# AdaLN attention, then two windowed-attention and gated-MLP layers

A Trainium2 kernel in raw Bass, and a series of changes to it. Each change is traced through the code, then its result is given.

Every engine runs the same loop over two batches, cut into phases that `phase_end` closes with a barrier on `bar`. In the attention phase 16 heads run as eight pairs: projections use PSUM banks 0 to 3, and value, maximum, sum and output tiles pass through a two-bank ring on banks 6 and 7, counted by `ring_full` (tensor engine) and `ring_free` (Vector engine). Each of the two local layers walks 16 windows of 128 tokens: `project_qk` fills banks 4 and 5, the Scalar engine squares them into `qk_sq`, the Vector engine sums, rotates and normalises, and `turn_qk` transposes the result back into the same banks. The Pool engine supplies the inverse norms and scales the probabilities. All order between engines, and much of it within one engine, comes from semaphore counts, most of which grow by a fixed amount per window, head or batch.

## The inputs

The reference program's inputs, by name, type and shape:

~~~text
L0_attn_x: float32 [2, 2048, 256]
L0_attn_Wq: float32 [256, 1024]
L0_attn_bq: float32 [1024]
L0_attn_Wk: float32 [256, 1024]
L0_attn_bk: float32 [1024]
L0_attn_Wv: float32 [256, 1024]
L0_attn_bv: float32 [1024]
L0_attn_Wo: float32 [1024, 256]
L0_attn_bo: float32 [256]
L0_ffn_wqkv: float32 [2, 256, 1536]
L0_ffn_q_scale: float32 [2, 64]
L0_ffn_k_scale: float32 [2, 64]
L0_ffn_wo: float32 [2, 512, 256]
L0_ffn_ln_g: float32 [2, 256]
L0_ffn_ln_b: float32 [2, 256]
L0_ffn_w1: float32 [2, 256, 1364]
L0_ffn_b1: float32 [2, 1364]
L0_ffn_w2: float32 [2, 682, 256]
L0_ffn_b2: float32 [2, 256]
L0_c: float32 [2, 256]
L0_wmod: float32 [256, 1536]
~~~

## The kernel

This version passes the check below. Parts that the changes do not touch are left out, as marked.

~~~python
from contextlib import ExitStack
import numpy as np
import concourse.bass as bass
from concourse import mybir
F32 = mybir.dt.float32
F32R = mybir.dt.float32r
BF16 = mybir.dt.bfloat16
ALU = mybir.AluOpType
ACT = mybir.ActivationFunctionType
AX_X = mybir.AxisListType.X
P = 128
B, N, D = 2, 2048, 256
HALVES = D // P
T = 512
CHUNKS = N // T
EPS = 1e-5
HEADS, DH = 16, 64
PAIRS = HEADS // 2
KT = N // P
CP = CHUNKS // 2
STEPS = CP * KT
PRING = 4
SUM_DVE = (3, 7, 12)
SUM_POOL = tuple(k for k in range(KT) if k not in SUM_DVE)
JOIN = -1
POOL_SEQ = SUM_POOL[1:-1] + (JOIN,) + SUM_POOL[-1:]
POOL_OPS = len(POOL_SEQ)
DVE_OPS = len(SUM_DVE)
QK_ITEMS, V_ITEMS = CHUNKS, 4
V_TILES = KT // V_ITEMS
WO_ITEMS = CHUNKS * HALVES
RING_MAX = KT * CHUNKS
RING_PAIR = 2 * (RING_MAX + 1 + CP) + V_ITEMS + WO_ITEMS
RING_PRO = V_ITEMS + RING_MAX + 1
ATT_SCALE = 1.0 / np.sqrt(np.float32(DH))
LAYERS, LHEADS, WIN = 2, 8, 128
INNER = LHEADS * DH
LPAIRS = LHEADS // 2
WINDOWS = N // WIN
ITEMS = 2
IH = LHEADS // ITEMS
HID = int(D * 4 * 2 / 3)
HID_TILES = [(o, min(P, HID - o)) for o in range(0, HID, P)]
HT = len(HID_TILES)
HID_LAST = HID_TILES[-1][1]
HID_COLS = HID + HT * P
QK_SCALE = 8.0
MASKED = -1.0e30
# ... lines 49 to 71 left out
def adaln_block(nc, x, Wq, bq, Wk, bk, Wv, bv, Wo, bo, wqkv, q_scale, k_scale, wo, ln_g, ln_b, w1, b1, w2, b2,
            c_in, wmod, eye, rot, masks, out):
    ctx = ExitStack()
    with ctx, nc.allow_non_contiguous_dma(reason="small per-feature vectors, a feature a partition"):
        def sb(name, shape, dt=F32, at=ctx):
            return at.enter_context(nc.sbuf_tensor(name, shape, dt))
        def sem(name):
            return ctx.enter_context(nc.semaphore(name))
# ... lines 80 to 168 left out
        psum = ctx.enter_context(nc.psum_tensor("psum", [P, 8, T], F32))
        QK_B, V_B, OL_B, NORM_AT = 4, 6, 7, 3
        S_BANK, O_BANK, M_BANK = 0, 4, 6
# ... lines 172 to 204 left out
        GROUPS = STEPS // 2
        SUM0_GROUP = (KT + 5) // 2
        def max_places(outs):
            weight = [4] * (GROUPS - 1) + [0]
            weight[0] = 0
            weight[SUM0_GROUP + 1:SUM0_GROUP + 3] = [0, 2]
            for g in outs:
                weight[g] = 3
            return [-(-RING_MAX * sum(weight[:g + 1]) // sum(weight)) for g in range(GROUPS)]
# ... lines 214 to 243 left out
        IN_RING = ("max", "turn", "sum", "out", "proj_v")
# ... lines 245 to 254 left out
        FIRST, MIDDLE, LAST = 0, 1, 2
        PLAN = [pair_plan(True, False), pair_plan(False, False), pair_plan(False, True)]
        VALUES_READ = RING_PRO - WO_ITEMS - 1
        def place(which, hh, kind):
            return [r for k, _, r in PLAN[which][hh] if k == kind][-1]
        def head_index(b, hp, hh):
            return b * HEADS + hp * 2 + hh
        def ring_base(b, hp):
            return b * (RING_PAIR * PAIRS) + hp * RING_PAIR
        OFF_S, OFF_POOL, OFF_DVE, OFF_RING = STEPS, CP * POOL_OPS, CP * DVE_OPS, RING_PAIR
        def pool_used(kt):
            return 1 if kt == SUM_POOL[0] else POOL_SEQ.index(kt) + 1
        def phase_end(eng, b, phase):
            eng.drain().then_inc(bar, 1)
            eng.wait_ge(bar, b * (5 * PH) + 5 * (phase + 1))
            eng.sem_inc(bar_left, 1)
        LW_L = 16 * 10
        LW_B = LW_L * (1 + LAYERS)
        LN_B = CHUNKS * (2 + LAYERS)
        def ln_mean(pe, n, src):
            pe.wait_ge(ln_c, n + 1)
            for h in range(HALVES):
                mm = pe.matmul(psum[:, 0, :], ones_ln[:], src(h), start=(h == 0), stop=(h == HALVES - 1))
            mm.then_inc(ln_mu, 1)
        def ln_variance(pe, n, par):
            pe.wait_ge(ln_sq, n + 1)
            pe.wait_ge(ln_sd, n + 1)
            for h in range(HALVES):
                mm = pe.matmul(psum[:, 1, :], ones_ln[:], lns[par][:, h, :], start=(h == 0), stop=(h == HALVES - 1))
            mm.then_inc(ln_var, 1)
        def ln_square(act, n, par):
            act.wait_ge(ln_c, n + 2)
            act.wait_ge(ln_var, n + 1)
            act.activation(lns[par][:], lnc[par][:], ACT.Square).then_inc(ln_sq, 1)
        def ln_deviation(act, n, par):
            act.wait_ge(ln_var, n + 3)
            act.wait_ge(ln_done, n + 1)
            act.activation(lnr[par][:], psum[:, 1, :], ACT.Sqrt, bias=epst[:, 0:1]).then_inc(ln_sd, 1)
        def ln_centre(dve, n, par, src):
            dve.wait_ge(ln_mu, n + 1)
            dve.wait_ge(ln_done, n + 1)
            for h in range(HALVES):
                op = dve.tensor_tensor(lnc[par][:, h, :], src(h), psum[:, 0, :], ALU.subtract)
            op.then_inc(ln_c, 1)
        def ln_inverse(dve, n, par):
            dve.wait_ge(ln_sd, n + 2)
            dve.wait_ge(ln_sq, n + 1)
            dve.reciprocal(lnr[par][:], lnr[par][:]).then_inc(ln_r, 1)
        def ln_gain(dve, n, par, gain):
            dve.wait_ge(ln_r, n * 3 + 1)
            for h in range(HALVES):
                dve.scalar_tensor_tensor(lnc[par][:, h, :], lnc[par][:, h, :], gain(h), lnr[par][:],
                                         ALU.mult, ALU.mult).then_inc(ln_r, 1)
            dve.wait_ge(ln_r, n * 3 + 3)
        def ln_scale(dve, n, par, dst, gain, shift):
            ln_inverse(dve, n, par)
            ln_gain(dve, n, par, gain)
            for h in range(HALVES):
                op = dve.tensor_scalar(dst(h), lnc[par][:, h, :], shift(h), None, ALU.add)
            op.then_inc(ln_done, 1)
        def xt(c):
            return lambda h: xT[:, h, c * T:(c + 1) * T]
        def ln_pe(pe, n0):
            ln_mean(pe, n0, xt(0))
            for c in range(CHUNKS):
                if c + 1 < CHUNKS:
                    ln_mean(pe, n0 + c + 1, xt(c + 1))
                ln_variance(pe, n0 + c, c % 2)
        def ln_act(act, n0):
            ln_square(act, n0, 0)
            for c in range(CHUNKS):
                if c + 1 < CHUNKS:
                    ln_square(act, n0 + c + 1, (c + 1) % 2)
                ln_deviation(act, n0 + c, c % 2)
        def ln_dve(dve, n0, dst, gain, shift):
            ln_centre(dve, n0, 0, xt(0))
            for c in range(CHUNKS):
                if c + 1 < CHUNKS:
                    ln_centre(dve, n0 + c + 1, (c + 1) % 2, xt(c + 1))
                ln_scale(dve, n0 + c, c % 2, dst(c), gain, shift)
        def layer_index(b, l):
            return b * LAYERS + l
        def columns(t0, size, shifted=0):
            start = t0 + (1 - shifted)
            return slice(start, start + size) if isinstance(start, int) else bass.ds(start, size)
        def windows(eng, prologue, body):
            prologue()
            for par in range(2):
                body(0, par, par == 1, True, True)
            with eng.Fori(1, WINDOWS // 2 - 1) as i:
                for par in range(2):
                    body(i, par, True, True, True)
            for par in range(2):
                body(WINDOWS // 2 - 1, par, True, par == 0, False)
        def mlp(eng, prologue, chunk):
            prologue()
            with eng.Fori(0, CHUNKS // 2 - 1) as i:
                for par in range(2):
                    chunk(i, par, True)
            for par in range(2):
                chunk(CHUNKS // 2 - 1, par, par == 0)
        @block.sync
        def _(sp):
            for dst, src in ((identf[:], eye), (bo_t[:], bo.rearrange("(m p) -> p m", p=P)),
                             (bv_t[:], bv.rearrange("(m p) -> p m", p=P)),
                             (csil[:, 0, :], c_in[:, 0:P].rearrange("b p -> p b")),
                             (csil[:, 1, :], c_in[:, P:D].rearrange("b p -> p b")),
                             (wmod_sb, wmod.rearrange("(h p) n -> p h n", p=P)),
                             ):
                sp.dma_start(dst, src).then_inc(ld, 16)
            sp.dma_start(prob[0][:].rearrange("p (m n) -> p m n", n=D), Wo[0:4 * P, :].rearrange("(m p) n -> p m n", p=P)).then_inc(ld, 16)
            sp.dma_start(prob[1][:].rearrange("p (m n) -> p m n", n=D), Wo[4 * P:8 * P, :].rearrange("(m p) n -> p m n", p=P)).then_inc(ld, 16)
            sp.wait_ge(su_d, 8)
            sp.sem_inc(mrow, 16)
            with sp.Fori(0, B) as b:
                for t in range(KT):
                    if t >= 4:
                        sp.wait_ge(tp_full, b * KT + (t - 4) + 1)
                    sp.dma_start(tok[t % 4][:], x[bass.ds(b, 1), t * P:(t + 1) * P, :].rearrange("o p d -> (o p) d")).then_inc(x_in[t % 4], 16)
                phase_end(sp, b, PH_LOAD)
                phase_end(sp, b, PH_LN1)
                def load_head(hexpr, s):
                    cols = slice(hexpr * DH, hexpr * DH + DH) if isinstance(hexpr, int) else bass.ds(hexpr * DH, DH)
                    for w, lo in ((Wq, 0), (Wk, DH)):
                        sp.dma_start(wqk_h[s][:, :, lo:lo + DH], w[:, cols].rearrange("(h p) n -> p h n", p=P)).then_inc(w_in[s], 16)
                    sp.dma_start(bqk_h[s][0:DH, :], bq[cols].rearrange("(p o) -> p o", o=1)).then_inc(w_in[s], 16)
                    sp.dma_start(bqk_h[s][DH:P, :], bk[cols].rearrange("(p o) -> p o", o=1)).then_inc(w_in[s], 16)
                def load_wo(hp):
                    sp.dma_start(wo_p[:], Wo[bass.ds(hp * P, P), :]).then_inc(wo_in, 16)
                def load_wv(hp):
                    cols = slice(hp * P, hp * P + P) if isinstance(hp, int) else bass.ds(hp * P, P)
                    sp.dma_start(wv_p[:], Wv[:, cols].rearrange("(h p) n -> p h n", p=P)).then_inc(wv_in, 16)
                def store_max(b, hp, at, s):
                    sp.wait_ge(ring_free, OFF_RING + 2 + ring_base(b, hp) + at + 1)
                    sp.dma_start(qlm[s][DH:DH + 1, :].bitcast(F32).rearrange("o (t p) -> o t p", p=P),
                                 nmx[:].bitcast(F32)).then_inc(mrow, 16)
                def free_head(b, hp, hh):
                    sp.wait_ge(pj_dup, head_index(b, hp, hh) * QK_ITEMS + QK_ITEMS)
                    sp.wait_ge(pj_dve, head_index(b, hp, hh) * QK_ITEMS + QK_ITEMS)
                def pair(b, hp, which):
                    if which != LAST:
                        sp.wait_ge(ring_full, OFF_RING + ring_base(b, hp) + VALUES_READ)
                        load_wv(hp + 1)
                        for hh in range(2):
                            free_head(b, hp, hh)
                            load_head(hp * 2 + 2 + hh, hh)
                    if which != FIRST:
                        sp.wait_ge(ring_full, OFF_RING + ring_base(b, hp) + place(which, 0, "out") + 1)
                    load_wo(hp)
                    store_max(b, hp, place(which, 0, "turn"), 1)
# ... lines 405 to 418 left out
                def load_attention(l):
                    at_l = slice(l, l + 1) if isinstance(l, int) else bass.ds(l, 1)
                    sp.dma_start(rot_l[:], rot.rearrange("(w p) t d -> p w t d", p=P)).then_inc(lw_in, 16)
                    for h in range(HALVES):
                        sp.dma_start(wqkv_l[:, h, :], wqkv[at_l, h * P:(h + 1) * P, :].rearrange("o p n -> (o p) n")).then_inc(lw_in, 16)
                    sp.dma_start(wo_l[:], wo[at_l].rearrange("o (k p) n -> p (o k) n", p=P)).then_inc(lw_in, 16)
                    for j, v in ((0, q_scale), (2, k_scale)):
                        row = v[at_l, :]
                        sp.dma_start(scales[:, j, :], row.broadcast_to([P, DH])).then_inc(lw_in, 16)
                        for o in range(2):
                            sp.dma_start(scales[:, j + 1, o * 32:(o + 1) * 32], row[:, (1 - o) * 32:(2 - o) * 32].broadcast_to([P, 32])).then_inc(lw_in, 16)
                def load_mlp(l):
                    at_l = bass.ds(l, 1)
# ... lines 432 to 436 left out
                    for dst, src in ((vec_g, ln_g), (vec_b, ln_b), (vec_b2, b2)):
                        sp.dma_start(dst[:], src[at_l, :].rearrange("o (h p) -> p (o h)", p=P)).then_inc(l1_in, 16)
                    for j in range(2):
                        sp.dma_start(vec_b1[:, j, 0:HT - 1], b1[at_l, j * HID:j * HID + full].rearrange("o (k p) -> p (o k)", p=P)).then_inc(l1_in, 16)
# ... lines 441 to 456 left out
        def _(pool):
# ... lines 458 to 465 left out
            with pool.Fori(0, B) as b:
                phase_end(pool, b, PH_LOAD)
                phase_end(pool, b, PH_LN1)
                def head_sums(G):
                    for cp in range(CP):
                        for i, kt in enumerate(POOL_SEQ):
                            n = G * (CP * POOL_OPS) + OFF_POOL + cp * POOL_OPS + i
                            pool.wait_ge(pool_sum, n)
                            if kt == JOIN:
                                pool.wait_ge(dve_sum, G * (CP * DVE_OPS) + OFF_DVE + (cp + 1) * DVE_OPS)
                                pool.tensor_tensor(acc_p[cp][:], acc_p[cp][:], acc_d[cp][:], ALU.add).then_inc(pool_sum, 1)
                                continue
                            pool.wait_ge(exp_done, G * STEPS + cp * KT + kt + 1)
                            first = acc_p[cp] if i else prob[SUM_POOL[0] % PRING]
                            pool.tensor_tensor(acc_p[cp][:], first[:], prob[kt % PRING][:], ALU.add).then_inc(pool_sum, 1)
                with pool.Fori(0, PAIRS) as hp:
                    for hh in range(2):
                        head_sums(head_index(b, hp, hh))
                phase_end(pool, b, PH_ATT)
                phase_end(pool, b, PH_LN2)
                with pool.Fori(0, LAYERS) as l:
                    n0 = layer_index(b, l) * WINDOWS
                    def inverse_norm(n):
                        pool.wait_ge(ss_done, n * 2 + 2)
                        pool.tensor_tensor(rnorm[:], ssc[:], minus_half[:, 0:1].broadcast_to([P, 2 * LHEADS]), ALU.pow).then_inc(rn_done, 1)
                    def scale_probs(n, it):
                        pool.wait_ge(lrcp_done, n * ITEMS + it + 1)
                        hs = slice(it * IH, (it + 1) * IH)
                        pool.tensor_tensor(lp[:, hs, :], lp[:, hs, :], lrcp[:, hs].unsqueeze(2).broadcast_to([P, IH, 2 * WIN]), ALU.mult).then_inc(lp_done, 1)
                    def pool_prologue():
                        inverse_norm(n0)
                        inverse_norm(n0 + 1)
                    def pool_window(i, par, before, next1, next2):
                        n = n0 + i * 2 + par
                        scale_probs(n, 0)
                        scale_probs(n, 1)
                        if next2:
                            inverse_norm(n + 2)
                    windows(pool, pool_prologue, pool_window)
                    pool.wait_ge(w_hi, layer_index(b, l) * 2 + 1)
                    pool.tensor_tensor(w1_low[:, :, 0:2 * HID], w1_l[:, :, 0:2 * HID], w1_h[:, :, 0:2 * HID], ALU.subtract).then_inc(w_lo, 1)
                    pool.wait_ge(w_hi, layer_index(b, l) * 2 + 2)
                    pool.tensor_tensor(w2_low[:, 0:HT - 1, :], w2_l[:, 0:HT - 1, :], w2_h[:, 0:HT - 1, :], ALU.subtract).then_inc(w_lo, 1)
                    pool.wait_ge(w_lo, layer_index(b, l) * 3 + 2)
                    pool.tensor_tensor(w2_low[0:HID_LAST, HT - 1, :], w2_l[0:HID_LAST, HT - 1, :], w2_h[0:HID_LAST, HT - 1, :], ALU.subtract).then_inc(w_lo, 1)
                    phase_end(pool, b, PH_L0 + l * 2)
                    def gated_low(k, t, size):
                        pool.wait_ge(ug_hi, k + 1)
                        pool.wait_ge(ug_lo, k + 2)
                        pool.tensor_tensor(ug_l[t % 3][0:size, :], uf[t % 2][0:size, :], ug_h[t % 3][0:size, :], ALU.subtract).then_inc(ug_lo, 1)
                    with pool.Fori(0, CHUNKS) as c:
# ... lines 517 to 521 left out
        def _(act):
# ... lines 523 to 526 left out
            with act.Fori(0, B) as b:
# ... lines 528 to 534 left out
                def project(G, s):
                    for i in range(QK_ITEMS):
                        cols = slice(i * T, (i + 1) * T)
                        ps = psum[:, S_BANK + i % 4, :]
                        act.wait_ge(pj_full, G * QK_ITEMS + i + 1)
                        act.activation(qhh[s][0:DH, cols], ps[0:DH], ACT.Identity, bias=bqk_h[s][0:DH, 0:1])
                        act.activation(klh[s][DH:P, cols], ps[DH:P], ACT.Identity, bias=bqk_h[s][DH:P, 0:1]).then_inc(pj_hi, 1)
                        act.wait_ge(pj_hi, G * QK_ITEMS + i + 1)
                        act.activation(qhh[s][DH:P, cols], qhh[s][0:DH, cols], ACT.Copy).then_inc(pj_dup, 1)
                def exps(G):
                    for t in range(STEPS):
# ... lines 546 to 566 left out
                with act.Fori(0, LAYERS) as l:
                    n0 = layer_index(b, l) * WINDOWS
                    def square(n):
                        act.wait_ge(qk_full, n + 1)
                        act.activation(qk_sq[:], psum[:, QK_B:QK_B + 2, :].rearrange("p a n -> p (a n)"), ACT.Square).then_inc(sq_done, 1)
                    def read_turned(n, par):
                        act.wait_ge(qkT_full, n + 1)
                        qT = psum[:, QK_B, :].rearrange("p (m n) -> p m n", n=WIN)
                        act.activation(q_even[0:DH], qT[0:DH], ACT.Copy)
                        act.activation(q_odd[DH:P], qT[DH:P], ACT.Copy)
                        act.activation(k_l[:, :, par, :], psum[:, QK_B + 1, :].rearrange("p (m n) -> p m n", n=WIN), ACT.Copy).then_inc(qkT_read, 1)
                    def read_values(n, par):
                        act.wait_ge(vl_full, n + 1)
                        act.activation(v_l[par][:], psum[:, V_B, :], ACT.Copy).then_inc(vl_read, 1)
# ... lines 581 to 587 left out
                    def read_probs(n, it):
                        act.wait_ge(lpT_full, n * ITEMS + it + 1)
                        act.activation(lpT[:, it * IH:(it + 1) * IH].rearrange("p h s n -> p (h s n)"),
                                       psum[:, 2 * it:2 * it + 2, :].rearrange("p a n -> p (a n)"), ACT.Copy).then_inc(lpT_read, 1)
# ... lines 592 to 598 left out
                    def act_prologue():
                        square(n0)
                        read_values(n0, 0)
                        read_turned(n0, 0)
                        square(n0 + 1)
# ... lines 604 to 622 left out
                    def act_norm(c, par):
                        ln_square(act, q0 + c, par)
                        ln_deviation(act, q0 + c, par)
# ... lines 626 to 642 left out
        def _(dve):
# ... lines 644 to 661 left out
            with dve.Fori(0, B) as b:
# ... lines 663 to 666 left out
                dve.wait_ge(mod_ok, b * 2 + 1)
                dve.tensor_tensor(gabo[:], modb[:, 4:6], bo_all[:], ALU.mult).then_inc(mod_ok, 1)
                dve.wait_ge(mod_ok, b * 2 + 2)
                ln_dve(dve, b * LN_B, lambda c: lambda h: hT[:, h, c * T:(c + 1) * T],
# ... lines 671 to 674 left out
                def proj_qk(G, s, i):
                    cols = slice(i * T, (i + 1) * T)
                    ps = psum[:, S_BANK + i % 4, :]
                    dve.wait_ge(pj_hi, G * QK_ITEMS + i + 1)
                    dve.tensor_copy(kh1[s][0:DH, cols], klh[s][DH:P, cols])
                    dve.scalar_tensor_tensor(qlm[s][0:DH, cols], ps[0:DH], bqk_h[s][0:DH, 0:1], qhh[s][0:DH, cols], ALU.add, ALU.subtract)
                    dve.scalar_tensor_tensor(klh[s][0:DH, cols], ps[DH:P], bqk_h[s][DH:P, 0:1], klh[s][DH:P, cols], ALU.add, ALU.subtract).then_inc(pj_dve, 1)
                def ring_wait(rb, i):
                    dve.wait_ge(ring_full, OFF_RING + rb + i + 1)
                    return psum[:, M_BANK + i % 2, :]
                def proj_v(rb, r, i):
                    ps = ring_wait(rb, r)
                    dve.tensor_copy(vv[:, i * V_TILES:(i + 1) * V_TILES, :], ps.rearrange("p (t d) -> p t d", d=P)).then_inc(ring_free, 1)
                def max_tile(rb, i, j):
                    ps = ring_wait(rb, i)
                    dve.tensor_reduce(mx4[:, j // CHUNKS, j % CHUNKS:j % CHUNKS + 1], ps, AX_X, ALU.max).then_inc(ring_free, 1)
                def max_all(rb, r):
                    dve.wait_ge(ring_free, OFF_RING + 2 + rb + r)
                    dve.tensor_reduce(mx1[:], mx4[:], AX_X, ALU.max).then_inc(mx_red, 1)
                def max_neg(G, rb, r):
                    ps = ring_wait(rb, r)
                    dve.wait_ge(mrow, G * 16 + 16)
                    dve.tensor_scalar(nmx[:], ps[0:KT, 0:P], -1.0, None, ALU.mult).then_inc(ring_free, 1)
                def add_sum(G, cp, j):
                    kt = SUM_DVE[j]
                    dve.wait_ge(exp_done, G * STEPS + cp * KT + kt + 1)
                    if j:
                        dve.wait_ge(dve_sum, G * (CP * DVE_OPS) + OFF_DVE + cp * DVE_OPS + j)
                        dve.tensor_tensor(acc_d[cp][:], acc_d[cp][:], prob[kt % PRING][:], ALU.add).then_inc(dve_sum, 1)
                    else:
                        dve.tensor_copy(acc_d[cp][:], prob[kt % PRING][:]).then_inc(dve_sum, 1)
                def normalise(G, rb, i, hh, cp):
                    ps = ring_wait(rb, i)
                    dve.reciprocal(rcp[:], ps).then_inc(ring_free, 1)
                    dve.wait_ge(ring_free, OFF_RING + 2 + rb + i + 1)
                    dve.wait_ge(pv_done, G * STEPS + OFF_S + (cp + 1) * KT)
                    for j in range(2):
# ... lines 712 to 715 left out
                def out_tile(rb, i, j):
                    ps = ring_wait(rb, i)
                    c, m = divmod(j, HALVES)
                    xs = xT[:, m, c * T:(c + 1) * T]
                    dve.scalar_tensor_tensor(xs, ps, modb[:, 4 + m:5 + m], xs, ALU.mult, ALU.add).then_inc(ring_free, 1)
                def head(b, hp, hh, plan):
                    G, rb, s = head_index(b, hp, hh), ring_base(b, hp), hh
# ... lines 723 to 735 left out
                        elif kind == "proj_qk":
                            proj_qk(G + 2, s, j)
                        elif kind == "proj_v":
                            proj_v(rb, r, j)
                        elif kind == "out":
                            out_tile(rb, r, j)
                for i in range(QK_ITEMS):
                    proj_qk(head_index(b, 0, 0), 0, i)
                for i in range(V_ITEMS):
                    proj_v(ring_base(b, 0), i, i)
                for i in range(QK_ITEMS):
                    proj_qk(head_index(b, 0, 1), 1, i)
                for j in range(RING_MAX):
                    max_tile(ring_base(b, 0), V_ITEMS + j, j)
                max_all(ring_base(b, 0), RING_PRO - 1)
                max_neg(head_index(b, 0, 0), ring_base(b, 0), RING_PRO - 1)
                for hh in range(2):
                    head(b, 0, hh, PLAN[FIRST][hh])
                with dve.Fori(1, PAIRS - 1) as hp:
                    for hh in range(2):
                        head(b, hp, hh, PLAN[MIDDLE][hh])
                for hh in range(2):
                    head(b, PAIRS - 1, hh, PLAN[LAST][hh])
                phase_end(dve, b, PH_ATT)
                ln_dve(dve, b * LN_B + CHUNKS, lambda c: lambda h: xf[:, h, columns(c * T, T)],
                       lambda h: modb[:, 8 + h:9 + h], lambda h: modb[:, 6 + h:7 + h])
# ... lines 762 to 764 left out
                for z in (xf[:, :, 0:1], x1[:, :, 0:1], q_even[DH:P], q_odd[0:DH],
                          w1_h[:, :, 2 * HID:].bitcast(F32), w1_low[:, :, 2 * HID:].bitcast(F32)):
                    dve.memset(z, 0.0)
                dve.tensor_copy(identb[:], identf[:]).then_inc(msk_ok, 1)
                phase_end(dve, b, PH_LN2)
                with dve.Fori(0, LAYERS) as l:
                    n0 = layer_index(b, l) * WINDOWS
                    def window_input(n, w, par):
                        for h in range(HALVES):
                            op = dve.tensor_scalar(hc[par][:, h, :], xf[:, h, columns(w * WIN, WIN, shifted=h)], 1.0, None, ALU.mult)
                        op.then_inc(hc_ok, 1)
                    def rotate_start(n, w):
                        dve.wait_ge(sq_done, n + 1)
                        dve.tensor_reduce(ssq[:], qk_sq[:].rearrange("p (h d) -> p h d", d=DH), AX_X, ALU.add).then_inc(ss_done, 1)
                        dve.wait_ge(ss_done, n * 2 + 1)
                        dve.tensor_scalar(ssc[:], ssq[:], 1e-24, None, ALU.max).then_inc(ss_done, 1)
                        at = bass.ds(w, 1) if not isinstance(w, int) else slice(w, w + 1)
                        qk = psum[:, QK_B:QK_B + 2, :].rearrange("p a (h d) -> p a h d", d=DH)
                        u = qk_u[:].rearrange("p (a h d) -> p a h d", a=2, d=DH)
                        v = qk_w[:].rearrange("p (a h d) -> p a h d", a=2, d=DH)
                        tab = rot_l[:, at].rearrange("p o (a t) d -> p (o a) t d", a=2)
                        for a in range(2):
                            dve.tensor_tensor(u[:, a], qk[:, a], tab[:, a, 0:1, :].broadcast_to([P, LHEADS, DH]), ALU.mult)
                            for o in range(2):
                                dst, src = slice(o * 32, (o + 1) * 32), slice((1 - o) * 32, (2 - o) * 32)
                                op = dve.tensor_tensor(v[:, a, :, dst], qk[:, a, :, src],
                                                       tab[:, a, 1:2, dst].broadcast_to([P, LHEADS, 32]), ALU.mult)
                        op.then_inc(ru_done, 1)
                    def rotate_add(n):
                        dve.wait_ge(ru_done, n * 2 + 1)
                        dve.tensor_tensor(qk_u[:], qk_u[:], qk_w[:], ALU.add).then_inc(ru_done, 1)
                    def rotate_norm(n):
                        dve.wait_ge(ru_done, n * 2 + 2)
                        dve.wait_ge(rn_done, n + 1)
                        dve.tensor_tensor(qk_w[:].rearrange("p (h d) -> p h d", d=DH), qk_u[:].rearrange("p (h d) -> p h d", d=DH),
                                          rnorm[:].unsqueeze(2).broadcast_to([P, 2 * LHEADS, DH]), ALU.mult).then_inc(rot_done, 1)
                    def item_max(n, it):
                        hs = slice(it * IH, (it + 1) * IH)
                        dve.wait_ge(ls_full, n * ITEMS + it + 1)
                        dve.tensor_reduce(lmax[:, hs], psum[:, 2 * it:2 * it + 2, :].rearrange("p a (h k) -> p (a h) k", k=2 * WIN), AX_X, ALU.max).then_inc(lmx_done, 1)
                        dve.wait_ge(lmx_done, n * ITEMS + it + 1)
                        dve.tensor_scalar(lneg[:, hs], lmax[:, hs], -QK_SCALE, None, ALU.mult).then_inc(lneg_done, 1)
                    def item_rcp(n, it):
                        hs = slice(it * IH, (it + 1) * IH)
                        dve.wait_ge(lexp_done, n * ITEMS + it + 1)
                        dve.reciprocal(lrcp[:, hs], lsum[:, hs]).then_inc(lrcp_done, 1)
                    def dve_prologue():
                        window_input(n0, 0, 0)
                        window_input(n0 + 1, 1, 1)
                        dve.memset(k_l[:, :, 1, :], 0.0)
                        dve.memset(v_l[1][:], 0.0).then_inc(zp_ok, 1)
                        dve.wait_ge(lw_in, b * LW_B + (l + 1) * LW_L)
                        dve.tensor_tensor(rot_l[:].rearrange("p w t d -> p w (t d)"), rot_l[:].rearrange("p w t d -> p w (t d)"),
                                          scales[:].rearrange("p t d -> p (t d)").unsqueeze(1).broadcast_to([P, WINDOWS, 4 * DH]), ALU.mult).then_inc(rot_ok, 1)
                        dve.wait_ge(rot_ok, layer_index(b, l) + 1)
                        rotate_start(n0, 0)
                        rotate_add(n0)
                        rotate_norm(n0)
                        rotate_start(n0 + 1, 1)
                    def residual(n, w):
                        dve.wait_ge(lo_full, n + 1)
                        cols = columns(w * WIN, WIN)
                        dve.tensor_tensor(x1[:, :, cols], xf[:, :, cols], psum[:, OL_B, 0:HALVES * WIN].rearrange("p (h n) -> p h n", n=WIN), ALU.add).then_inc(lo_read, 1)
                    def dve_window(i, par, before, next1, next2):
                        w = i * 2 + par
                        n = n0 + w
                        item_max(n, 0)
                        if next1:
                            rotate_add(n + 1)
                        item_max(n, 1)
                        item_rcp(n, 0)
                        if next1:
                            rotate_norm(n + 1)
                        if before:
                            residual(n - 1, w - 1)
                        item_rcp(n, 1)
                        if next2:
                            dve.wait_ge(vl_full, n + 1)
                            window_input(n + 2, w + 2, par)
                            rotate_start(n + 2, w + 2)
                        if not next1:
                            residual(n, w)
                    windows(dve, dve_prologue, dve_window)
                    phase_end(dve, b, PH_L0 + l * 2)
                    m0, q0 = layer_index(b, l) * CHUNKS, b * LN_B + 2 * CHUNKS + l * CHUNKS
                    dve.wait_ge(l1_in, (layer_index(b, l) + 1) * (16 * 11))
                    def gain(h):
                        return vec_g[:, h:h + 1]
                    def shift(h):
                        return vec_b[:, h:h + 1]
                    def shifted_src(c):
                        return lambda h: x1[:, h, columns(c * T, T, shifted=h)]
# ... lines 857 to 864 left out
                    def dve_mlp_prologue():
                        ln_centre(dve, q0, 0, shifted_src(0))
                        ln_inverse(dve, q0, 0)
                        ln_gain(dve, q0, 0, gain)
                        split_norm(m0, q0, 0)
                    def dve_chunk(i, par, has_next):
                        c = i * 2 + par
                        m = m0 + c
                        for t, (o, size) in enumerate(HID_TILES):
# ... lines 874 to 878 left out
                            dve.scalar_tensor_tensor(uf[t % 2][0:size, :], psum[0:size, 2 + t % 2, :], vec_b1[0:size, 0, t:t + 1], gl[t % 2][0:size, :],
                                                     ALU.add, ALU.mult).then_inc(ug_done, 1)
                            if has_next and t == NORM_AT:
                                ln_inverse(dve, q0 + c + 1, 1 - par)
# ... lines 883 to 901 left out
        def _(pe):
# ... lines 903 to 913 left out
            pe.wait_ge(cst, 2)
            pe.wait_ge(su_d, 8)
            pe.sem_inc(ring_full, OFF_RING)
            pe.sem_inc(pv_done, OFF_S)
            pe.sem_inc(ln_var, 2)
            pe.sem_inc(down_done, 3)
            with pe.Fori(0, B) as b:
# ... lines 921 to 930 left out
                def ring_slot(rb, r):
                    pe.wait_ge(ring_free, OFF_RING + rb + r + 1)
                    return psum[:, M_BANK + r % 2, :]
                def proj_qk(G, s, i, use):
                    if i == 0:
                        pe.wait_ge(w_in[s], 64 * use)
                    for h in range(HALVES):
                        mm = pe.matmul(psum[:, S_BANK + i, :], wqk_h[s][:, h, :], hT[:, h, i * T:(i + 1) * T],
                                       start=(h == 0), stop=(h == HALVES - 1))
                    mm.then_inc(pj_full, 1)
                def proj_v(rb, r, i, use):
                    ps = ring_slot(rb, r)
                    if i == 0:
                        pe.wait_ge(wv_in, 16 * use)
                    for t in range(V_TILES):
                        tt = i * V_TILES + t
                        for h in range(HALVES):
                            mm = pe.matmul(ps[:, t * P:(t + 1) * P], hT[:, h, tt * P:(tt + 1) * P], wv_p[:, h, :],
                                           start=(h == 0), stop=(h == HALVES - 1))
                    mm.then_inc(ring_full, 1)
                def max_tile(rb, r, s, j):
                    qt, c = divmod(j, CHUNKS)
                    ps = ring_slot(rb, r)
                    pe.matmul(ps, qhh[s][0:DH, qt * P:(qt + 1) * P], kh1[s][0:DH, c * T:(c + 1) * T],
                              start=True, stop=True).then_inc(ring_full, 1)
                def turn(G, rb, r):
                    ps = ring_slot(rb, r)
                    pe.wait_ge(mx_red, G + 1)
                    pe.transpose(ps[0:KT, 0:P], mx1[:], identf[:]).then_inc(ring_full, 1)
                def projected(G, items):
                    pe.wait_ge(pj_dup, G * QK_ITEMS + items)
                    pe.wait_ge(pj_dve, G * QK_ITEMS + items)
                def scores(G, s, t):
                    cp, kt = divmod(t, KT)
# ... lines 965 to 973 left out
                def values(G, rb, s, t):
                    cp, kt = divmod(t, KT)
                    if s == 0 and t == 0:
                        pe.wait_ge(ring_free, OFF_RING + 2 + rb + VALUES_READ)
                    pe.wait_ge(exp_done, G * STEPS + t + 1)
                    if kt == 0:
# ... lines 980 to 984 left out
                def sums(G, rb, r, cp):
                    ps = ring_slot(rb, r)
                    pe.wait_ge(pool_sum, G * (CP * POOL_OPS) + OFF_POOL + (cp + 1) * POOL_OPS)
                    for j in range(2):
                        mm = pe.matmul(ps[j * DH:(j + 1) * DH], ones[:], acc_p[cp][:, j * T:(j + 1) * T], start=True, stop=True)
                    mm.then_inc(ring_full, 1)
                def out_tile(G, rb, r, j, use):
                    c, m = divmod(j, HALVES)
                    ps = ring_slot(rb, r)
                    if j == 0:
                        pe.wait_ge(wo_in, 16 * use)
                        pe.wait_ge(o_free, G * CP + CP + CP)
                    pe.matmul(ps, wo_p[:, m * P:(m + 1) * P], oT[:, c * T:(c + 1) * T], start=True, stop=True).then_inc(ring_full, 1)
                def head(b, hp, hh, which):
                    G, rb, s = head_index(b, hp, hh), ring_base(b, hp), hh
# ... lines 1000 to 1020 left out
                        elif kind == "out":
                            if tail:
                                out_tile(G, rb, r, j, b * PAIRS + hp + 1)
                            else:
                                out_tile(G - 1, rb, r, j, b * PAIRS + hp)
                for i in range(QK_ITEMS):
                    proj_qk(head_index(b, 0, 0), 0, i, b * PAIRS + 1)
                for i in range(V_ITEMS):
                    proj_v(ring_base(b, 0), i, i, b * PAIRS + 1)
                projected(head_index(b, 0, 0), QK_ITEMS)
                for i in range(QK_ITEMS):
                    proj_qk(head_index(b, 0, 1), 1, i, b * PAIRS + 1)
                for j in range(RING_MAX):
                    max_tile(ring_base(b, 0), V_ITEMS + j, 0, j)
                turn(head_index(b, 0, 0), ring_base(b, 0), RING_PRO - 1)
                pe.sem_inc(bar_left, 1)
                for hh in range(2):
                    head(b, 0, hh, FIRST)
                with pe.Fori(1, PAIRS - 1) as hp:
                    for hh in range(2):
                        head(b, hp, hh, MIDDLE)
                for hh in range(2):
                    head(b, PAIRS - 1, hh, LAST)
                phase_end(pe, b, PH_ATT)
                ln_pe(pe, b * LN_B + CHUNKS)
                phase_end(pe, b, PH_LN2)
                with pe.Fori(0, LAYERS) as l:
# ... lines 1048 to 1050 left out
                    def project_qk(n, par):
                        pe.wait_ge(hc_ok, n + 1)
                        pe.wait_ge(qkT_read, n + 1)
                        for a in range(2):
                            for h in range(HALVES):
                                mm = pe.matmul(psum[:, QK_B + a, :], hc[par][:, h, :], wqkv_l[:, h, a * INNER:(a + 1) * INNER],
                                               start=(h == 0), stop=(h == HALVES - 1))
                        mm.then_inc(qk_full, 1)
                    def project_v(n, par):
                        pe.wait_ge(vl_read, n + 1)
                        for h in range(HALVES):
                            mm = pe.matmul(psum[:, V_B, :], hc[par][:, h, :], wqkv_l[:, h, 2 * INNER:3 * INNER],
                                           start=(h == 0), stop=(h == HALVES - 1))
                        mm.then_inc(vl_full, 1)
                    def turn_qk(n):
                        pe.wait_ge(rot_done, n + 1)
                        for a in range(2):
                            for p in range(LPAIRS):
                                mm = pe.transpose(psum[:, QK_B + a, p * WIN:(p + 1) * WIN], qk_w[:, a * INNER + p * P:a * INNER + (p + 1) * P], identf[:])
                        mm.then_inc(qkT_full, 1)
# ... lines 1071 to 1113 left out
                    def pe_prologue():
                        project_qk(n0, 0)
                        project_v(n0, 0)
                        turn_qk(n0)
                        project_qk(n0 + 1, 1)
                        pe.wait_ge(zp_ok, layer_index(b, l) + 1)
# ... lines 1120 to 1140 left out
                    def shifted_src(c):
                        return lambda h: x1[:, h, columns(c * T, T, shifted=h)]
                    def pe_mlp_prologue():
                        ln_mean(pe, q0, shifted_src(0))
                        ln_variance(pe, q0, 0)
# ... lines 1146 to 1169 left out
                    def pe_mlp_prologue():
                        ln_mean(pe, q0, shifted_src(0))
                        ln_variance(pe, q0, 0)
                        pe.wait_ge(w_lo, (layer_index(b, l) + 1) * 3)
                        up(m0, q0, 0, 0)
# ... lines 1175 to 1199 left out
_INS = ["L0_attn_x", "L0_attn_Wq", "L0_attn_bq", "L0_attn_Wk", "L0_attn_bk", "L0_attn_Wv", "L0_attn_bv", "L0_attn_Wo",
        "L0_attn_bo", "L0_ffn_wqkv", "L0_ffn_q_scale", "L0_ffn_k_scale", "L0_ffn_wo", "L0_ffn_ln_g", "L0_ffn_ln_b",
        "L0_ffn_w1", "L0_ffn_b1", "L0_ffn_w2", "L0_ffn_b2", "L0_c", "L0_wmod"]
def kernel(**inputs):
# ... lines 1204 to 1208 left out
    args = [nc.dram_tensor(n, a.shape, mybir.dt.from_np(a.dtype), kind="ExternalInput").ap() for n, a in arrays.items()]
    out = nc.dram_tensor("out", (B, N, D), F32, kind="ExternalOutput").ap()
# ... lines 1211 to 1214 left out
~~~

## The check

Each version is built for the chip and then run in the instruction-level simulator with its race detector on. The run must end, and the outputs must be finite and agree with the reference within bounds. A version can fail by a data race (a PSUM bank conflict among them), a semaphore race, a deadlock, NaN or inf, wrong values, a read of memory that it has not written, or a refusal by the build. The simulator fills memory that was never written with NaN and refuses most reads of bytes that still belong to an earlier tile.

## Change 1, to the kernel above

~~~diff
--- before.py
+++ after.py
@@ -364,7 +364,6 @@
                 sp.dma_start(dst, src).then_inc(ld, 16)
             sp.dma_start(prob[0][:].rearrange("p (m n) -> p m n", n=D), Wo[0:4 * P, :].rearrange("(m p) n -> p m n", p=P)).then_inc(ld, 16)
             sp.dma_start(prob[1][:].rearrange("p (m n) -> p m n", n=D), Wo[4 * P:8 * P, :].rearrange("(m p) n -> p m n", p=P)).then_inc(ld, 16)
-            sp.wait_ge(su_d, 8)
             sp.sem_inc(mrow, 16)
             with sp.Fori(0, B) as b:
                 for t in range(KT):
@@ -745,8 +744,9 @@
                     proj_v(ring_base(b, 0), i, i)
                 for i in range(QK_ITEMS):
                     proj_qk(head_index(b, 0, 1), 1, i)
-                for j in range(RING_MAX):
-                    max_tile(ring_base(b, 0), V_ITEMS + j, j)
+                for qt in range(KT):
+                    dve.wait_ge(ring_full, OFF_RING + ring_base(b, 0) + V_ITEMS + (qt + 1) * CHUNKS)
+                    dve.tensor_reduce(mx4[:, qt, :], psum[:, 4 * (qt % 2):4 * (qt % 2) + 4, :], AX_X, ALU.max).then_inc(ring_free, CHUNKS)
                 max_all(ring_base(b, 0), RING_PRO - 1)
                 max_neg(head_index(b, 0, 0), ring_base(b, 0), RING_PRO - 1)
                 for hh in range(2):
@@ -774,10 +774,7 @@
                             op = dve.tensor_scalar(hc[par][:, h, :], xf[:, h, columns(w * WIN, WIN, shifted=h)], 1.0, None, ALU.mult)
                         op.then_inc(hc_ok, 1)
                     def rotate_start(n, w):
-                        dve.wait_ge(sq_done, n + 1)
-                        dve.tensor_reduce(ssq[:], qk_sq[:].rearrange("p (h d) -> p h d", d=DH), AX_X, ALU.add).then_inc(ss_done, 1)
-                        dve.wait_ge(ss_done, n * 2 + 1)
-                        dve.tensor_scalar(ssc[:], ssq[:], 1e-24, None, ALU.max).then_inc(ss_done, 1)
+                        dve.wait_ge(qk_full, n + 1)
                         at = bass.ds(w, 1) if not isinstance(w, int) else slice(w, w + 1)
                         qk = psum[:, QK_B:QK_B + 2, :].rearrange("p a (h d) -> p a h d", d=DH)
                         u = qk_u[:].rearrange("p (a h d) -> p a h d", a=2, d=DH)
@@ -790,6 +787,10 @@
                                 op = dve.tensor_tensor(v[:, a, :, dst], qk[:, a, :, src],
                                                        tab[:, a, 1:2, dst].broadcast_to([P, LHEADS, 32]), ALU.mult)
                         op.then_inc(ru_done, 1)
+                        dve.wait_ge(sq_done, n + 1)
+                        dve.tensor_reduce(ssq[:], qk_sq[:].rearrange("p (h d) -> p h d", d=DH), AX_X, ALU.add).then_inc(ss_done, 1)
+                        dve.wait_ge(ss_done, n * 2 + 1)
+                        dve.tensor_scalar(ssc[:], ssq[:], 1e-24, None, ALU.max).then_inc(ss_done, 1)
                     def rotate_add(n):
                         dve.wait_ge(ru_done, n * 2 + 1)
                         dve.tensor_tensor(qk_u[:], qk_u[:], qk_w[:], ALU.add).then_inc(ru_done, 1)
@@ -1030,8 +1031,13 @@
                 projected(head_index(b, 0, 0), QK_ITEMS)
                 for i in range(QK_ITEMS):
                     proj_qk(head_index(b, 0, 1), 1, i, b * PAIRS + 1)
-                for j in range(RING_MAX):
-                    max_tile(ring_base(b, 0), V_ITEMS + j, 0, j)
+                projected(head_index(b, 0, 1), QK_ITEMS)
+                for qt in range(KT):
+                    pe.wait_ge(ring_free, OFF_RING + 2 + ring_base(b, 0) + V_ITEMS + max(qt - 1, 0) * CHUNKS)
+                    for c in range(CHUNKS):
+                        mm = pe.matmul(psum[:, 4 * (qt % 2) + c, :], qhh[0][0:DH, qt * P:(qt + 1) * P], kh1[0][0:DH, c * T:(c + 1) * T],
+                                       start=True, stop=True)
+                    mm.then_inc(ring_full, CHUNKS)
                 turn(head_index(b, 0, 0), ring_base(b, 0), RING_PRO - 1)
                 pe.sem_inc(bar_left, 1)
                 for hh in range(2):
~~~

The change drops the sync engine's `su_d` wait, computes the prologue maxima four PSUM banks at a time, and makes `rotate_start` wait on `qk_full` and rotate before reducing `qk_sq`. Two things are to be checked: whether each four-bank group is free before the matmuls overwrite it, and whether `square` and `rotate_start` may read the `QK_B` banks with only `qk_full` ordering them.

`max_all` counts `ring_free` as `OFF_RING + 2 + rb` plus the items freed. Group `qt` therefore waits for the four value items and `max(qt - 1, 0)` whole groups of four, so the group two back, the last tenant of its four banks, has been reduced. Banks 0 to 3 also held the second head's projections, and `projected(head_index(b, 0, 1), QK_ITEMS)` waits for both readers of those. Each reduce waits for `V_ITEMS + (qt + 1) * CHUNKS` items. The groups are free in time.

`project_qk` fills banks 4 and 5 and raises `qk_full`. `square(n)` waits for n + 1 and reads both banks on the Scalar engine. `rotate_start` now waits for the same n + 1, and its six multiplies read the same banks on the Vector engine. `dve.wait_ge(sq_done, n + 1)` now stands behind those multiplies, and `square` waits for nothing from them.

One increment releases both engines onto bank 4. The Trainium skill's page on PSUM says two engines' reads of one bank and quadrant collide and can return wrong data: a data race.

Verdict: it fails with a data race.

Result: the version failed with a data race.

~~~text
PsumBankConflict: PSUM bank conflict (core 0): Activation READ(psum) and the earlier DVE READ(psum) both use PSUM bank 4, partitions 0-31, and nothing orders them: the earlier instruction is DVE instruction #1576 and engine Activation is only synchronized with DVE instructions through #1568. Two engines may not access one 2048-byte PSUM bank within the same 32-partition quadrant at the same time, reads included and whether or not their bytes overlap (here partitions 0-127 on DVE and 0-127 on Activation): the bank is one single-ported RAM per partition and the hardware does not arbitrate. On trn2 the NEFF runs to completion and NRT reports TRAINIUM_NC_ERROR_TYPE_PSUM_COLLISION (NRT_EXEC_COMPLETED_WITH_ERR, code 1004), a colliding read can return corrupted data and a colliding Activation or DVE write is mostly dropped; measured for every pairing of a PE write, an Activation read or write and a DVE read or write in one block, clean across quadrants and across banks. Order the two with a semaphore wait, or put them on different banks. (neuron-cc's scheduler fences such pairs, in a pass concourse does not run; Tile serializes the accesses to each PSUM bank.)
[cut]
~~~

## Change 2, to the kernel above

~~~diff
--- before.py
+++ after.py
@@ -364,7 +364,6 @@
                 sp.dma_start(dst, src).then_inc(ld, 16)
             sp.dma_start(prob[0][:].rearrange("p (m n) -> p m n", n=D), Wo[0:4 * P, :].rearrange("(m p) n -> p m n", p=P)).then_inc(ld, 16)
             sp.dma_start(prob[1][:].rearrange("p (m n) -> p m n", n=D), Wo[4 * P:8 * P, :].rearrange("(m p) n -> p m n", p=P)).then_inc(ld, 16)
-            sp.wait_ge(su_d, 8)
             sp.sem_inc(mrow, 16)
             with sp.Fori(0, B) as b:
                 for t in range(KT):
@@ -778,18 +777,20 @@
                         dve.tensor_reduce(ssq[:], qk_sq[:].rearrange("p (h d) -> p h d", d=DH), AX_X, ALU.add).then_inc(ss_done, 1)
                         dve.wait_ge(ss_done, n * 2 + 1)
                         dve.tensor_scalar(ssc[:], ssq[:], 1e-24, None, ALU.max).then_inc(ss_done, 1)
+                        rotate_terms(n, w, 0)
+                    def rotate_terms(n, w, a):
                         at = bass.ds(w, 1) if not isinstance(w, int) else slice(w, w + 1)
-                        qk = psum[:, QK_B:QK_B + 2, :].rearrange("p a (h d) -> p a h d", d=DH)
-                        u = qk_u[:].rearrange("p (a h d) -> p a h d", a=2, d=DH)
-                        v = qk_w[:].rearrange("p (a h d) -> p a h d", a=2, d=DH)
-                        tab = rot_l[:, at].rearrange("p o (a t) d -> p (o a) t d", a=2)
-                        for a in range(2):
-                            dve.tensor_tensor(u[:, a], qk[:, a], tab[:, a, 0:1, :].broadcast_to([P, LHEADS, DH]), ALU.mult)
-                            for o in range(2):
-                                dst, src = slice(o * 32, (o + 1) * 32), slice((1 - o) * 32, (2 - o) * 32)
-                                op = dve.tensor_tensor(v[:, a, :, dst], qk[:, a, :, src],
-                                                       tab[:, a, 1:2, dst].broadcast_to([P, LHEADS, 32]), ALU.mult)
-                        op.then_inc(ru_done, 1)
+                        qk = psum[:, QK_B + a, :].rearrange("p (h d) -> p h d", d=DH)
+                        half = slice(a * INNER, (a + 1) * INNER)
+                        u = qk_u[:, half].rearrange("p (h d) -> p h d", d=DH)
+                        v = qk_w[:, half].rearrange("p (h d) -> p h d", d=DH)
+                        tab = rot_l[:, at, 2 * a:2 * a + 2].rearrange("p o t d -> p (o t) d")
+                        dve.tensor_tensor(u, qk, tab[:, 0:1, :].broadcast_to([P, LHEADS, DH]), ALU.mult)
+                        for o in range(2):
+                            dst, src = slice(o * 32, (o + 1) * 32), slice((1 - o) * 32, (2 - o) * 32)
+                            op = dve.tensor_tensor(v[:, :, dst], qk[:, :, src], tab[:, 1:2, dst].broadcast_to([P, LHEADS, 32]), ALU.mult)
+                        if a == 1:
+                            op.then_inc(ru_done, 1)
                     def rotate_add(n):
                         dve.wait_ge(ru_done, n * 2 + 1)
                         dve.tensor_tensor(qk_u[:], qk_u[:], qk_w[:], ALU.add).then_inc(ru_done, 1)
@@ -818,6 +819,7 @@
                                           scales[:].rearrange("p t d -> p (t d)").unsqueeze(1).broadcast_to([P, WINDOWS, 4 * DH]), ALU.mult).then_inc(rot_ok, 1)
                         dve.wait_ge(rot_ok, layer_index(b, l) + 1)
                         rotate_start(n0, 0)
+                        rotate_terms(n0, 0, 1)
                         rotate_add(n0)
                         rotate_norm(n0)
                         rotate_start(n0 + 1, 1)
@@ -830,10 +832,11 @@
                         n = n0 + w
                         item_max(n, 0)
                         if next1:
-                            rotate_add(n + 1)
+                            rotate_terms(n + 1, w + 1, 1)
                         item_max(n, 1)
                         item_rcp(n, 0)
                         if next1:
+                            rotate_add(n + 1)
                             rotate_norm(n + 1)
                         if before:
                             residual(n - 1, w - 1)
@@ -1030,8 +1033,13 @@
                 projected(head_index(b, 0, 0), QK_ITEMS)
                 for i in range(QK_ITEMS):
                     proj_qk(head_index(b, 0, 1), 1, i, b * PAIRS + 1)
-                for j in range(RING_MAX):
-                    max_tile(ring_base(b, 0), V_ITEMS + j, 0, j)
+                projected(head_index(b, 0, 1), QK_ITEMS)
+                for qt in range(KT):
+                    pe.wait_ge(ring_free, OFF_RING + 2 + ring_base(b, 0) + V_ITEMS + max(qt - 1, 0) * CHUNKS)
+                    for c in range(CHUNKS):
+                        mm = pe.matmul(psum[:, 4 * (qt % 2) + c, :], qhh[0][0:DH, qt * P:(qt + 1) * P], kh1[0][0:DH, c * T:(c + 1) * T],
+                                       start=True, stop=True)
+                    mm.then_inc(ring_full, CHUNKS)
                 turn(head_index(b, 0, 0), ring_base(b, 0), RING_PRO - 1)
                 pe.sem_inc(bar_left, 1)
                 for hh in range(2):
~~~

The change drops the sync engine's `su_d` wait, splits the rotation into two `rotate_terms` halves, and has the tensor engine write the prologue's score tiles in four-bank groups. Two things are to be checked: whether `max_tile` reads each tile from the bank where the matmul puts it, and whether `ru_done` reaches `rotate_add`'s count only after both halves of `qk_u` and `qk_w` are written.

The tensor engine writes `psum[:, 4 * (qt % 2) + c, :]`: group 0 in banks 0 to 3, group 1 in banks 4 to 7, with four counts of `ring_full` after each group's last matmul. The Vector engine still runs `max_tile(ring_base(b, 0), V_ITEMS + j, j)`, whose `ring_wait` returns `psum[:, M_BANK + i % 2, :]`, bank 6 or 7. For j = 0, i is 4 and the wait asks for five ring items; four value items and group 0 make eight. So it passes after group 0 and reads bank 6, where no tile of group 0 lies.

Group 1 waits for `V_ITEMS + max(qt - 1, 0) * CHUNKS` freed items, which is four, the same count that released group 0. Its matmul with c = 2 writes bank 6 while `max_tile` reads it, and the Vector engine has waited only for group 0.

On `ru_done`, the a = 0 half adds nothing and stands ahead in the strict FIFO Vector queue; the a = 1 half's last product brings the count to 2n + 1. That place holds, but bank 6 is raced.

Verdict: it fails with a data race.

Result: the version failed with a data race.

~~~text
PsumBankConflict: PSUM bank conflict (core 0): DVE READ(psum) and the earlier PE WRITE(psum) both use PSUM bank 6, partitions 0-31, and nothing orders them: the earlier instruction is PE instruction #143 and engine DVE is only synchronized with PE instructions through #140. Two engines may not access one 2048-byte PSUM bank within the same 32-partition quadrant at the same time, reads included and whether or not their bytes overlap (here partitions 0-127 on PE and 0-127 on DVE): the bank is one single-ported RAM per partition and the hardware does not arbitrate. On trn2 the NEFF runs to completion and NRT reports TRAINIUM_NC_ERROR_TYPE_PSUM_COLLISION (NRT_EXEC_COMPLETED_WITH_ERR, code 1004), a colliding read can return corrupted data and a colliding Activation or DVE write is mostly dropped; measured for every pairing of a PE write, an Activation read or write and a DVE read or write in one block, clean across quadrants and across banks. Order the two with a semaphore wait, or put them on different banks. (neuron-cc's scheduler fences such pairs, in a pass concourse does not run; Tile serializes the accesses to each PSUM bank.)
[cut]
~~~

## Change 3, to the kernel above

~~~diff
--- before.py
+++ after.py
@@ -364,7 +364,6 @@
                 sp.dma_start(dst, src).then_inc(ld, 16)
             sp.dma_start(prob[0][:].rearrange("p (m n) -> p m n", n=D), Wo[0:4 * P, :].rearrange("(m p) n -> p m n", p=P)).then_inc(ld, 16)
             sp.dma_start(prob[1][:].rearrange("p (m n) -> p m n", n=D), Wo[4 * P:8 * P, :].rearrange("(m p) n -> p m n", p=P)).then_inc(ld, 16)
-            sp.wait_ge(su_d, 8)
             sp.sem_inc(mrow, 16)
             with sp.Fori(0, B) as b:
                 for t in range(KT):
@@ -488,19 +487,25 @@
                     def inverse_norm(n):
                         pool.wait_ge(ss_done, n * 2 + 2)
                         pool.tensor_tensor(rnorm[:], ssc[:], minus_half[:, 0:1].broadcast_to([P, 2 * LHEADS]), ALU.pow).then_inc(rn_done, 1)
+                    def rotate_add(n):
+                        pool.wait_ge(ru_done, n * 2 + 1)
+                        pool.tensor_tensor(qk_u[:], qk_u[:], qk_w[:], ALU.add).then_inc(ru_done, 1)
                     def scale_probs(n, it):
                         pool.wait_ge(lrcp_done, n * ITEMS + it + 1)
                         hs = slice(it * IH, (it + 1) * IH)
                         pool.tensor_tensor(lp[:, hs, :], lp[:, hs, :], lrcp[:, hs].unsqueeze(2).broadcast_to([P, IH, 2 * WIN]), ALU.mult).then_inc(lp_done, 1)
                     def pool_prologue():
                         inverse_norm(n0)
+                        rotate_add(n0)
                         inverse_norm(n0 + 1)
+                        rotate_add(n0 + 1)
                     def pool_window(i, par, before, next1, next2):
                         n = n0 + i * 2 + par
                         scale_probs(n, 0)
                         scale_probs(n, 1)
                         if next2:
                             inverse_norm(n + 2)
+                            rotate_add(n + 2)
                     windows(pool, pool_prologue, pool_window)
                     pool.wait_ge(w_hi, layer_index(b, l) * 2 + 1)
                     pool.tensor_tensor(w1_low[:, :, 0:2 * HID], w1_l[:, :, 0:2 * HID], w1_h[:, :, 0:2 * HID], ALU.subtract).then_inc(w_lo, 1)
@@ -745,8 +750,9 @@
                     proj_v(ring_base(b, 0), i, i)
                 for i in range(QK_ITEMS):
                     proj_qk(head_index(b, 0, 1), 1, i)
-                for j in range(RING_MAX):
-                    max_tile(ring_base(b, 0), V_ITEMS + j, j)
+                for qt in range(KT):
+                    dve.wait_ge(ring_full, OFF_RING + ring_base(b, 0) + V_ITEMS + (qt + 1) * CHUNKS)
+                    dve.tensor_reduce(mx4[:, qt, :], psum[:, 4 * (qt % 2):4 * (qt % 2) + 4, :], AX_X, ALU.max).then_inc(ring_free, CHUNKS)
                 max_all(ring_base(b, 0), RING_PRO - 1)
                 max_neg(head_index(b, 0, 0), ring_base(b, 0), RING_PRO - 1)
                 for hh in range(2):
@@ -790,6 +796,10 @@
                                 op = dve.tensor_tensor(v[:, a, :, dst], qk[:, a, :, src],
                                                        tab[:, a, 1:2, dst].broadcast_to([P, LHEADS, 32]), ALU.mult)
                         op.then_inc(ru_done, 1)
+                        dve.wait_ge(sq_done, n + 1)
+                        dve.tensor_reduce(ssq[:], qk_sq[:].rearrange("p (h d) -> p h d", d=DH), AX_X, ALU.add).then_inc(ss_done, 1)
+                        dve.wait_ge(ss_done, n * 2 + 1)
+                        dve.tensor_scalar(ssc[:], ssq[:], 1e-24, None, ALU.max).then_inc(ss_done, 1)
                     def rotate_add(n):
                         dve.wait_ge(ru_done, n * 2 + 1)
                         dve.tensor_tensor(qk_u[:], qk_u[:], qk_w[:], ALU.add).then_inc(ru_done, 1)
@@ -818,7 +828,6 @@
                                           scales[:].rearrange("p t d -> p (t d)").unsqueeze(1).broadcast_to([P, WINDOWS, 4 * DH]), ALU.mult).then_inc(rot_ok, 1)
                         dve.wait_ge(rot_ok, layer_index(b, l) + 1)
                         rotate_start(n0, 0)
-                        rotate_add(n0)
                         rotate_norm(n0)
                         rotate_start(n0 + 1, 1)
                     def residual(n, w):
@@ -829,8 +838,6 @@
                         w = i * 2 + par
                         n = n0 + w
                         item_max(n, 0)
-                        if next1:
-                            rotate_add(n + 1)
                         item_max(n, 1)
                         item_rcp(n, 0)
                         if next1:
@@ -1030,8 +1037,13 @@
                 projected(head_index(b, 0, 0), QK_ITEMS)
                 for i in range(QK_ITEMS):
                     proj_qk(head_index(b, 0, 1), 1, i, b * PAIRS + 1)
-                for j in range(RING_MAX):
-                    max_tile(ring_base(b, 0), V_ITEMS + j, 0, j)
+                projected(head_index(b, 0, 1), QK_ITEMS)
+                for qt in range(KT):
+                    pe.wait_ge(ring_free, OFF_RING + 2 + ring_base(b, 0) + V_ITEMS + max(qt - 1, 0) * CHUNKS)
+                    for c in range(CHUNKS):
+                        mm = pe.matmul(psum[:, 4 * (qt % 2) + c, :], qhh[0][0:DH, qt * P:(qt + 1) * P], kh1[0][0:DH, c * T:(c + 1) * T],
+                                       start=True, stop=True)
+                    mm.then_inc(ring_full, CHUNKS)
                 turn(head_index(b, 0, 0), ring_base(b, 0), RING_PRO - 1)
                 pe.sem_inc(bar_left, 1)
                 for hh in range(2):
~~~

The change drops a `su_d` wait, groups the prologue maxima by four banks, moves `rotate_add` to the pool engine, and adds a sum-of-squares block at the end of `rotate_start`. Two things are to be checked: whether `ss_done` advances per window by what its waits on `n * 2` assume, and whether `ru_done` orders both engines' accesses to `qk_u` and `qk_w`.

The block at the top of `rotate_start` remains, so each window now raises `ss_done` four times, while the waits `n * 2 + 1` and `n * 2 + 2` assume two. In window 0 the first reduce writes `ssq` and makes the count 1; the wait for 1 passes; `tensor_scalar` reads `ssq` into `ssc` and makes it 2. Six products follow with no wait. The added block's `tensor_reduce` waits only for `sq_done`, already reached, and writes `ssq` again. The last `ss_done` wait covered the first reduce, so no wait orders this write after the `tensor_scalar` read.

The miscount is a second fault: with four counts after window 0, `inverse_norm(n0 + 1)` passes on window 0's `ssc`. The `ssq` write comes earlier in the stream. In a strict FIFO queue that rewrite of equal sums would not harm a chip; the miscount would.

For `qk_u` and `qk_w`, the pool's add waits for 2n + 1 and raises 2n + 2, for which `rotate_norm` waits. That place holds; `ssq` is a data race.

Verdict: it fails with a data race.

Result: the version failed with a data race.

~~~text
RaceCondition: Single-core race (core 0)
WRITE(ssq) without proper synchronization with prior op READ(ssq) which is DVE instruction #1575, but this WRITE is only synchronized with DVE instructions through #1574.
Prior Instruction I-5636 : DVE TensorScalarPtr wait:S[ss_done]>=R[DVE_tmp_5633] out=[dt.float32@ssc_set:[[16, 128], [1, 16]]] in=[dt.float32@ssq_set:[[16, 128], [1, 16]], 0.000000000000000000000001] op0=AluOpType.max reverse0=False op1=AluOpType.bypass reverse1=False apply_transpose=False is_tensor_scalar_addr=False is_scalar_tensor_tensor=False is_tensor_tensor_scan=False negate_second_output=False  update:S[ss_done]++1
[cut]
~~~

## Change 4, to the kernel above

~~~diff
--- before.py
+++ after.py
@@ -364,7 +364,6 @@
                 sp.dma_start(dst, src).then_inc(ld, 16)
             sp.dma_start(prob[0][:].rearrange("p (m n) -> p m n", n=D), Wo[0:4 * P, :].rearrange("(m p) n -> p m n", p=P)).then_inc(ld, 16)
             sp.dma_start(prob[1][:].rearrange("p (m n) -> p m n", n=D), Wo[4 * P:8 * P, :].rearrange("(m p) n -> p m n", p=P)).then_inc(ld, 16)
-            sp.wait_ge(su_d, 8)
             sp.sem_inc(mrow, 16)
             with sp.Fori(0, B) as b:
                 for t in range(KT):
@@ -745,8 +744,9 @@
                     proj_v(ring_base(b, 0), i, i)
                 for i in range(QK_ITEMS):
                     proj_qk(head_index(b, 0, 1), 1, i)
-                for j in range(RING_MAX):
-                    max_tile(ring_base(b, 0), V_ITEMS + j, j)
+                for qt in range(KT):
+                    dve.wait_ge(ring_full, OFF_RING + ring_base(b, 0) + V_ITEMS + (qt + 1) * CHUNKS)
+                    dve.tensor_reduce(mx4[:, qt, :], psum[:, 4 * (qt % 2):4 * (qt % 2) + 4, :], AX_X, ALU.max).then_inc(ring_free, CHUNKS)
                 max_all(ring_base(b, 0), RING_PRO - 1)
                 max_neg(head_index(b, 0, 0), ring_base(b, 0), RING_PRO - 1)
                 for hh in range(2):
@@ -790,6 +790,10 @@
                                 op = dve.tensor_tensor(v[:, a, :, dst], qk[:, a, :, src],
                                                        tab[:, a, 1:2, dst].broadcast_to([P, LHEADS, 32]), ALU.mult)
                         op.then_inc(ru_done, 1)
+                        dve.wait_ge(sq_done, n + 1)
+                        dve.tensor_reduce(ssq[:], qk_sq[:].rearrange("p (h d) -> p h d", d=DH), AX_X, ALU.add).then_inc(ss_done, 1)
+                        dve.wait_ge(ss_done, n * 2 + 1)
+                        dve.tensor_scalar(ssc[:], ssq[:], 1e-24, None, ALU.max).then_inc(ss_done, 1)
                     def rotate_add(n):
                         dve.wait_ge(ru_done, n * 2 + 1)
                         dve.tensor_tensor(qk_u[:], qk_u[:], qk_w[:], ALU.add).then_inc(ru_done, 1)
@@ -1030,8 +1034,13 @@
                 projected(head_index(b, 0, 0), QK_ITEMS)
                 for i in range(QK_ITEMS):
                     proj_qk(head_index(b, 0, 1), 1, i, b * PAIRS + 1)
-                for j in range(RING_MAX):
-                    max_tile(ring_base(b, 0), V_ITEMS + j, 0, j)
+                projected(head_index(b, 0, 1), QK_ITEMS)
+                for qt in range(KT):
+                    pe.wait_ge(ring_free, OFF_RING + 2 + ring_base(b, 0) + V_ITEMS + max(qt - 1, 0) * CHUNKS)
+                    for c in range(CHUNKS):
+                        mm = pe.matmul(psum[:, 4 * (qt % 2) + c, :], qhh[0][0:DH, qt * P:(qt + 1) * P], kh1[0][0:DH, c * T:(c + 1) * T],
+                                       start=True, stop=True)
+                    mm.then_inc(ring_full, CHUNKS)
                 turn(head_index(b, 0, 0), ring_base(b, 0), RING_PRO - 1)
                 pe.sem_inc(bar_left, 1)
                 for hh in range(2):
~~~

The change drops the sync engine's `su_d` wait, computes the prologue maxima in four-bank groups on both engines, and adds a sum-of-squares block at the end of `rotate_start`. Two things are to be checked: whether each bank group is drained before `ring_free` lets the matmuls reuse it, and whether `ss_done` advances per window by what `inverse_norm` and `rotate_start` count on.

The tensor engine starts group `qt` once `ring_free` shows the four value items and `max(qt - 1, 0)` groups of four freed, so the group two back on the same banks has been reduced. `projected(head_index(b, 0, 1), QK_ITEMS)` covers the projections in banks 0 to 3. The reduce waits for `V_ITEMS + (qt + 1) * CHUNKS` items and reads the same four banks. Both sides move by `CHUNKS`, and this place holds.

`rotate_start` keeps its opening block and gains a copy after the products. In window 0 the first `tensor_reduce` writes `ssq` and brings `ss_done` to 1, the wait for 1 passes, and `tensor_scalar` reads `ssq`. The copy then waits for `sq_done`, long satisfied, and writes `ssq`. No wait for `ss_done` at 2 stands between, so no wait orders this write after that read: a data race.

`ss_done` also gains four counts a window where `inverse_norm` expects two, so `inverse_norm(n0 + 1)` would take stale `ssc`; that comes later. The rewrite of equal sums would spare a chip the first fault, not this one.

Verdict: it fails with a data race.

Result: the version failed with a data race.

~~~text
RaceCondition: Single-core race (core 0)
WRITE(ssq) without proper synchronization with prior op READ(ssq) which is DVE instruction #1575, but this WRITE is only synchronized with DVE instructions through #1574.
Prior Instruction I-5616 : DVE TensorScalarPtr wait:S[ss_done]>=R[DVE_tmp_5613] out=[dt.float32@ssc_set:[[16, 128], [1, 16]]] in=[dt.float32@ssq_set:[[16, 128], [1, 16]], 0.000000000000000000000001] op0=AluOpType.max reverse0=False op1=AluOpType.bypass reverse1=False apply_transpose=False is_tensor_scalar_addr=False is_scalar_tensor_tensor=False is_tensor_tensor_scan=False negate_second_output=False  update:S[ss_done]++1
[cut]
~~~
